# A change to a kernel

A Trainium2 kernel in raw Bass. Each change is traced through the code before it is run; then its result is given, and at the end why.

## The kernel

This version passes the check below. Parts that the changes do not touch are left out, as marked.

~~~python
from contextlib import ExitStack
import concourse.bass as bass
from concourse import mybir
F32 = mybir.dt.float32
ALU = mybir.AluOpType
ACT = mybir.ActivationFunctionType
AX = mybir.AxisListType
P = 128
EPS = 1e-5
LAG = 3
def steps(pairs, groups, chunks):
    last = groups - 1
    out = [("xT", 0), ("xT", 1), ("bind",), ("self_scores", 0), ("xT", 2), ("self_scores", 1), ("self_out", 0),
           ("xT", 3), ("self_scores", 2), ("self_out", 1), ("norm1", 0), ("self_scores", 3), ("ctxT", 0, 0, 0),
           ("self_out", 2), ("norm1", 1), ("x1T", 0), ("ctxT", 0, 0, 1), ("self_out", 3), ("norm1", 2),
           ("x1T", 1), ("wqT", 0), ("wqT", 1), ("norm1", 3), ("x1T", 2), ("wqT", 2), ("wqT", 3), ("columns",),
           ("ctxT", 0, 1, 0), ("x1T", 3), ("ctxT", 0, 1, 1)]
    out += [("q", m) for m in range(4)]
    for m in range(4):
        out += [("g", m), ("c", m)]
    for j in range(pairs):
        out += [("scores", j, 0), ("ctxT", j, last, 0)]
        if j > 0:
            out.append(("norm2", j - 1))
        out.append(("ctxT", j, last, 1))
        out += [("scores", j, g) for g in range(1, groups)]
        out.append(("bias", j))
        if j > 0:
            out.append(("x2T", j - 1))
        if j + 1 < pairs:
            halves = [("ctxT", j + 1, g, h) for g in range(last) for h in range(2)]
        else:
            halves = [("ffn", (0, 1), c) for c in range(chunks)]
            out.append(("proj", (0, 1)))
        for g in range(groups):
            out += [halves.pop(0), ("exp", j, g)]
        out += halves
        if j + 1 == pairs:
            out += [("ffn_sum", (0, 1)), ("pT", j), ("ffn_out", (0, 1)), ("proj", (2,)), ("norm3", 0), ("norm3", 1)]
        else:
            out.append(("pT", j))
        out.append(("attend", j))
    out += [("ffn", (2,), c) for c in range(5)] + [("norm2", 3), ("ffn", (2,), 5), ("x2T", 3)]
    out += [("ffn", (2,), c) for c in range(6, chunks)] + [("ffn_sum", (2,)), ("proj", (3,))]
    out += [("ffn", (3,), 0), ("ffn", (3,), 1), ("ffn_out", (2,))] + [("ffn", (3,), c) for c in range(2, 6)]
    out += [("norm3", 2)] + [("ffn", (3,), c) for c in range(6, chunks)]
    out += [("ffn_sum", (3,)), ("ffn_out", (3,)), ("norm3", 3)]
    return out
def decoder_layer(nc, x, ctx, bv_q, bv_k, bv_v, Wq, bq, Wk, bk, U1, V1, U2, V2, b1, b2, out):
    B, T, D = x.shape
    S = ctx.shape[1]
    H, HD = bv_q.shape
    R = U1.shape[1]
    INTER = U2.shape[0]
    PAIRS = B // 2
    TP = P // 2
    KD = D // P
    KT = 12
    Q = S // KT
    GROUPS = 3
    KG = KT // GROUPS
    GC = KG * Q
    FC = -(-INTER // P)
    FT = INTER - (FC - 1) * P
    RING = 5
    SLOTS = 4
    SELF_SCALE = 4.0 * float(HD) ** -0.5
    X_SCALE = float(D) ** -0.5
    QA = 112
    assert D == 512 and HD == P and H == KD and R == P and Q * KT == S and Q <= P and GC <= 512
    assert PAIRS == 4 and T <= TP
    STEPS = steps(PAIRS, GROUPS, FC)
    es = ExitStack()
    with es:
        def sb(name, shape):
            return es.enter_context(nc.sbuf_tensor(name, shape, F32))
        def ps(name, shape):
            return es.enter_context(nc.psum_tensor(name, shape, F32))
        def sem(name):
            return es.enter_context(nc.semaphore(name))
        ctx_sb = sb("ctx_sb", [P, SLOTS, KT, D])
        ctxT = sb("ctxT", [P, 2, 2, KD, GC])
        prob = sb("prob", [P, KT, Q])
        probT = sb("probT", [P, KT, P])
        X = sb("X", [P, PAIRS, D])
        gT = sb("gT", [P, KD, B, TP])
        u2 = sb("u2", [P, FC, R])
        b2_rows = sb("b2_rows", [P, D])
        shared = sb("shared", [P, 8192 + KD * B * T])
        wkv = shared[:, 0:2048].rearrange("p (k x) -> p k x", k=KD)
        wqT = shared[:, 2048:4096].rearrange("p (k x) -> p k x", k=KD)
        qT = shared[:, 4096:6144].rearrange("p (k b t) -> p k b t", k=KD, b=B)
        x1T = shared[:, 6144:6144 + KD * B * T].rearrange("p (k b t) -> p k b t", k=KD, b=B)
        NMAX = 4 * T
        v1 = shared[:, 0:2 * INTER]
        at = 2 * INTER
        x2T = shared[:, at:at + KD * B * T].rearrange("p (k n) -> p k n", k=KD)
        at += KD * B * T
        prT = shared[:, at:at + NMAX]
        at += NMAX
        act = shared[:, at:at + FC * NMAX].rearrange("p (c n) -> p c n", c=FC)
        at += FC * NMAX
        gate = shared[:, at:at + 2 * NMAX].rearrange("p (a n) -> p a n", a=2)
        at += 2 * NMAX
        tanh = shared[:, at:at + 2 * NMAX].rearrange("p (a n) -> p a n", a=2)
        at += 2 * NMAX
        u1 = shared[:, at:at + KD * R].rearrange("p (k r) -> p k r", k=KD)
        at += KD * R
        v2 = shared[:, at:at + D]
        at += D
        assert at <= 8192 + KD * B * T
        zT = sb("zT", [P, 2, 2, TP])
        early = ctx_sb[:, SLOTS - 1].rearrange("p k x -> p (k x)")
        wq = early[:, 0:2048].rearrange("p (k x) -> p k x", k=KD)
        xT = early[:, 2048:3072].rearrange("p (a h t) -> p a h t", a=2, h=H)
        kqT = early[:, 3072:4096].rearrange("p (a h t) -> p a h t", a=2, h=H)
        selfp = early[:, 4096:5120].rearrange("p (a h t) -> p a h t", a=2, h=H)
        val = early[:, 5120:6144].rearrange("p (a n) -> p a n", a=2)
        ident = sb("ident", [P, P])
        mask = sb("mask", [P, P])
        NROW = 2 * KD + 2 * FC
# ... lines 122 to 146 left out
        psS = ps("psS", [P, GROUPS, 512])
# ... lines 148 to 153 left out
        ctx_in = [[sem(f"ctx_in{s}_{g}") for g in range(GROUPS)] for s in range(SLOTS)]
# ... lines 155 to 164 left out
        val_ready = sem("val_ready")
        tanh_ready = sem("tanh_ready")
        selfp_ready = sem("selfp_ready")
        var_ready = sem("var_ready")
        rstd_ready = sem("rstd_ready")
        x1_ready = sem("x1_ready")
        x2_ready = sem("x2_ready")
        x2b_ready = sem("x2b_ready")
        q_ready, c_ready, g_ready = sem("q_ready"), sem("c_ready"), sem("g_ready")
        scored = sem("scored")
        bias_ready = sem("bias_ready")
        exp_ready = sem("exp_ready")
        attended = sem("attended")
        turn_full = [sem("turn_full_act"), sem("turn_full_dve")]
        turned = [sem("turned_act"), sem("turned_dve")]
        worked = sem("worked")
        v_bound = sem("v_bound")
        summed = sem("summed")
        self_added = sem("self_added")
# ... lines 184 to 191 left out
        FFN_COUNT = {g: i for i, g in enumerate(((0, 1), (2,), (3,)))}
        turn_of, work_of = {}, {}
# ... lines 194 to 197 left out
        for s in STEPS:
# ... lines 199 to 210 left out
            if read is not None:
# ... lines 212 to 222 left out
                for d in done:
                    work_bank.append(len(job_read) % RING)
                    job_read.append((read, d))
        def turn(n):
            return ring[:, turn_bank[n]]
        def work(n):
            return ring[:, work_bank[n]]
        def wait_turned(eng, first, count=1):
            for e in range(2):
                counts = [c for by, c in turn_by[first:first + count] if by == e]
                if counts:
                    eng.wait_ge(turned[e], counts[-1])
        def wait_turn_full(eng, n):
            e, count = turn_by[n]
            eng.wait_ge(turn_full[e], count)
        def turned_into(step, i):
            n = turn_of[step] + i
# ... lines 240 to 245 left out
                return wqT[:, :, m * P:(m + 1) * P], bank.rearrange("p (k t) -> p k t", k=KD)
            if kind in ("x1T", "x2T"):
                src = bank.rearrange("p (k b t) -> p k b t", k=KD, b=2)[:, :, :, 0:T]
                p = step[1]
                if kind == "x1T":
                    return x1T[:, :, 2 * p:2 * p + 2, :], src
                return x2T[:, :, 2 * T * p:2 * T * (p + 1)].rearrange("p k (b t) -> p k b t", b=2), src
            if kind == "ctxT":
                _, j, g, h = step
                return ctxT[:, (GROUPS * j + g) % 2, h, i, :], bank[:, 0:GC]
            return probT[0:Q, KG * i:KG * i + KG, :], bank[0:Q].rearrange("p (k t) -> p k t", k=KG)
        def columns(group):
            return len(group) * 2 * T
        def wait_x(eng, p):
            if p < 2:
                eng.wait_ge(x_in[0], 32)
            else:
                eng.wait_ge(x_in[1], 32)
            if p == 3:
                eng.wait_ge(x_in[2], 32)
        def piece(c):
            return P if c < FC - 1 else FT
        block = es.enter_context(nc.Block())
        @block.sync
        def _(sp):
            def load_x(h, p0, count, rows_):
                src = bass.AP(tensor=x.tensor, offset=(2 * p0 + h) * T * D,
                              ap=[[D, rows_], [2 * T * D, count], [1, D]])
                sp.dma_start(X[h * TP:h * TP + rows_, p0:p0 + count, :], src).then_inc(x_in[p0 // 2 + p0 // 3], 16)
            load_x(0, 0, 2, TP)
            load_x(1, 0, 2, TP)
            load_x(0, 2, 2, TP)
            load_x(1, 2, 1, TP)
            load_x(1, 3, 1, T)
            sp.dma_start(X[TP + T:P, PAIRS - 1, :], x[0, 0:TP - T, :]).then_inc(x_in[2], 16)
            def load_ctx(b, g):
                slot = b % SLOTS
                if b >= SLOTS:
                    sp.wait_ge(attended, GROUPS * (b // 2 - SLOTS // 2) + g + 1)
                v = ctx[b].rearrange("(q k) x -> q k x", k=KT)
                ks = slice(KG * g, KG * g + KG)
                for q0, q1 in ((0, QA), (QA, Q)):
                    sp.dma_start(ctx_sb[q0:q1, slot, ks, :], v[q0:q1, ks, :]).then_inc(ctx_in[slot][g], 16)
            for g in range(GROUPS):
                for b in range(2):
                    load_ctx(b, g)
                if g == 0:
                    sp.dma_start(wq, Wq.rearrange("(k p) x -> p k x", p=P)).then_inc(wq_in, 16)
                    sp.wait_ge(rows_zero, 1)
                    sp.dma_start(rows[0:KD, :], bq.rearrange("(k p) -> k p", p=P)).then_inc(rows_in, 16)
                    sp.dma_start(rows[KD:2 * KD, :], bk.rearrange("(k p) -> k p", p=P)).then_inc(rows_in, 16)
                    for h in range(2):
                        r, o = 2 * KD + h * FC, h * INTER
# ... lines 299 to 302 left out
                if g == 1:
                    sp.dma_start(wkv, Wk.rearrange("(k p) x -> p k x", p=P)).then_inc(wk_in, 16)
                    sp.dma_start(b2_rows[:, :], b2.rearrange("(a n) -> a n", a=1).to_broadcast([P, D])).then_inc(b2_in, 16)
            n = work_of[("self_out", PAIRS - 1)]
            for g in range(GROUPS):
                load_ctx(2, g)
                if g == 0:
                    sp.wait_ge(worked, n + 1)
                    n = turn_of[("wqT", KD - 1)]
                    wait_turn_full(sp, n)
                load_ctx(3, g)
            sp.dma_start(u2[:, 0:FC - 1, :], U2[0:(FC - 1) * P].rearrange("(c p) r -> p c r", p=P)).then_inc(u_in, 16)
            sp.dma_start(u2[0:FT, FC - 1, :], U2[(FC - 1) * P:INTER]).then_inc(u_in, 16)
            n = work_of[("g", KD - 1)]
            sp.wait_ge(worked, n + 1)
            sp.dma_start(v1, V1).then_inc(v1_in, 16)
            sp.dma_start(u1, U1.rearrange("(k p) r -> p k r", p=P)).then_inc(u_in, 16)
            sp.dma_start(v2, V2).then_inc(u_in, 16)
            for j in range(SLOTS // 2, PAIRS):
                for g in range(GROUPS):
                    load_ctx(2 * j, g)
                    load_ctx(2 * j + 1, g)
            for p in range(PAIRS):
                sp.wait_ge(y_ready, p + 1)
                for h in range(2):
                    sp.dma_start(out[2 * p + h], X[h * TP:h * TP + T, p, :]).then_inc(out_sem, 16)
            sp.wait_ge(out_sem, 16 * B)
        @block.gpsimd
        def _(pool):
            chained = [0]
            def link(ins):
                chained[0] += 1
                ins.then_inc(pool_chain, 1)
                pool.wait_ge(pool_chain, chained[0])
# ... lines 337 to 353 left out
            norms = 0
            def inverse_deviation(layer, p):
                nonlocal norms
                norms += 1
                pool.wait_ge(var_ready, norms)
                link(nc.gpsimd.tensor_scalar(veps[:, layer, p:p + 1], mv[:, layer, p, 1:2], EPS, None, ALU.add))
                nc.gpsimd.tensor_tensor(rstd[:, layer, p:p + 1], veps[:, layer, p:p + 1], mhalf[:, :],
                                        ALU.pow).then_inc(rstd_ready, 1)
# ... lines 362 to 385 left out
        def _(sc):
# ... lines 387 to 389 left out
            def empty_turns(step, count):
                for i in range(count):
                    n = turn_of[step] + i
                    if turn_by[n][0] == 0:
                        wait_turn_full(sc, n)
                        o, src = turned_into(step, i)
                        nc.scalar.activation(o, src, ACT.Copy).then_inc(turned[0], 1)
            for step in STEPS:
                kind = step[0]
                if kind == "xT":
# ... lines 400 to 404 left out
                    if p == 0:
                        sc.wait_ge(qkc_ready, 1)
                    for h in range(H):
                        nc.scalar.activation(kqT[:, p % 2, h, :], turn(turn_of[step])[:, h * P:(h + 1) * P],
                                             ACT.Copy, scale=qkc[:, h:h + 1]).then_inc(kq_ready, 1)
                elif kind == "bind":
                    sc.wait_ge(v_bound, 1)
                    nc.scalar.activation(v_rows[:, :], psA[:, :], ACT.Copy).then_inc(v_rows_ready, 1)
                elif kind in ("wqT", "x1T"):
                    empty_turns(step, 1)
                elif kind == "x2T":
                    if step[1] == 0:
                        sc.wait_ge(v1_in, 16)
                    empty_turns(step, 1)
                elif kind == "ctxT":
                    _, j, g, h = step
                    n = GROUPS * j + g
                    if n >= 2 and h == 0:
                        sc.wait_ge(scored, n - 1)
                    empty_turns(step, KD)
                elif kind == "pT":
                    if step[1] >= 1:
                        sc.wait_ge(attended, GROUPS * step[1])
                    empty_turns(step, GROUPS)
                elif kind == "self_scores":
                    p, n = step[1], work_of[step]
                    sc.wait_ge(worked, n + 1)
                    if p >= 2:
                        m = work_of[("self_out", p - 2)]
                        sc.wait_ge(worked, m + 1)
                    nc.scalar.activation(selfp[:, p % 2], work(n).rearrange("p (h t) -> p h t", h=H),
                                         ACT.Tanh, scale=0.5 * SELF_SCALE).then_inc(tanh_ready, 1)
                elif kind == "q":
                    m, n = step[1], work_of[step]
                    sc.wait_ge(worked, n + 1)
                    if m == 0:
                        sc.wait_ge(consts, 3)
                        sc.wait_ge(cols_ready, 1)
                    nc.scalar.activation(qT[:, m, :, 0:T],
                                         work(n)[:, 0:B * T].rearrange("p (b t) -> p b t", b=B),
                                         ACT.Identity, bias=cols[:, m:m + 1]).then_inc(q_ready, 1)
                elif kind == "g":
                    m, n = step[1], work_of[step]
                    sc.wait_ge(worked, n + 1)
                    nc.scalar.activation(gT[:, m, :, 0:T],
                                         work(n)[:, 0:B * T].rearrange("p (b t) -> p b t", b=B),
                                         ACT.Copy).then_inc(g_ready, 1)
                elif kind == "exp":
                    _, j, g = step
                    if g == 0:
                        sc.wait_ge(bias_ready, j + 1)
                    if g == 0 and j >= 1:
                        wait_turn_full(sc, turn_of[("pT", j - 1)] + GROUPS - 1)
                        wait_turn_full(sc, turn_of[("pT", j - 1)] + GROUPS - 2)
                    nc.scalar.activation(prob[:, KG * g:KG * g + KG, :],
                                         psS[:, g, 0:GC].rearrange("p (k q) -> p k q", k=KG),
                                         ACT.Exp, bias=bias[:, :], scale=X_SCALE,
                                         accum_out=den[:, g:g + 1]).then_inc(exp_ready, 1)
                elif kind == "proj":
                    n, N = work_of[step], columns(step[1])
                    sc.wait_ge(worked, n + 1)
                    nc.scalar.activation(prT[:, 0:N], work(n)[:, 0:N], ACT.Copy).then_inc(pr_ready, 1)
                elif kind == "ffn":
                    _, group, c = step
                    n, N, f = work_of[step], columns(group), piece(step[2])
                    i = FFN_COUNT[group] * FC + c
                    sc.wait_ge(worked, n + 1)
                    if i >= 2:
                        sc.wait_ge(act_ready, i - 1)
                    nc.scalar.activation(tanh[0:f, i % 2, 0:N], work(n)[0:f, 0:N], ACT.Tanh,
                                         bias=hcols[0:f, c:c + 1], scale=0.5)
                    nc.scalar.activation(gate[0:f, i % 2, 0:N], work(n)[0:f, 0:N], ACT.Identity,
                                         bias=cols[0:f, 2 * KD + c:2 * KD + c + 1]).then_inc(gate_ready, 1)
                elif kind == "ffn_sum":
                    group = step[1]
                    sc.wait_ge(summed, FFN_COUNT[group] + 1)
                    nc.scalar.activation(zT[:, 0:len(group), :, 0:T],
                                         psZ[:, 0:columns(group)].rearrange("p (a b t) -> p a b t", b=2, t=T),
                                         ACT.Copy, scale=0.5).then_inc(z_ready, 1)
        @block.tensor
        def _(pe):
            jobs = [0]
            def next_bank():
                if jobs[0] >= RING:
                    pe.wait_ge(*job_read[jobs[0] - RING])
                jobs[0] += 1
                return ring[:, (jobs[0] - 1) % RING]
            pe.wait_ge(consts, 1)
            def inner_sum(group, c):
                i, N, f = FFN_COUNT[group] * FC + c, columns(group), piece(c)
                pe.wait_ge(act_ready, i + 1)
                if c == 0:
                    if FFN_COUNT[group] == 0:
                        pe.wait_ge(exp_ready, GROUPS * (PAIRS - 1) + 1)
                    else:
                        pe.wait_ge(z_ready, FFN_COUNT[group])
                mm = pe.matmul(psZ[:, 0:N], u2[0:f, c, :], act[0:f, c, 0:N], start=(c == 0), stop=(c == FC - 1))
                if c == FC - 1:
                    mm.then_inc(summed, 1)
            for step in STEPS:
                kind = step[0]
                if kind == "xT":
# ... lines 507 to 509 left out
                    for h in range(H):
                        mm = pe.transpose(bank[:, h * P:(h + 1) * P], X[:, p, h * P:(h + 1) * P], ident[:, :])
                    mm.then_inc(turn_full[turn_by[n][0]], 1)
                elif kind == "bind":
                    bank = next_bank()
# ... lines 515 to 522 left out
                elif kind == "self_scores":
# ... lines 524 to 526 left out
                    for h in range(H):
                        mm = pe.matmul(bank[:, h * P:(h + 1) * P], kqT[:, p % 2, h, :], xT[:, p % 2, h, :],
                                       start=True, stop=True)
                    mm.then_inc(worked, 1)
                elif kind == "self_out":
                    p, n = step[1], work_of[step]
# ... lines 533 to 535 left out
                    for h in range(H):
                        mm = pe.matmul(bank[:, h * P:(h + 1) * P], selfp[:, p % 2, h, :],
                                       val[:, p % 2, h * P:(h + 1) * P], start=True, stop=True)
                    mm.then_inc(worked, 1)
                elif kind == "wqT":
                    m, n = step[1], turn_of[step]
# ... lines 542 to 544 left out
                    for k in range(KD):
                        mm = pe.transpose(bank[:, k * P:(k + 1) * P], wq[:, m, k * P:(k + 1) * P], ident[:, :])
                    mm.then_inc(turn_full[turn_by[n][0]], 1)
                elif kind in ("x1T", "x2T"):
                    p, n = step[1], turn_of[step]
                    pe.wait_ge(x1_ready if kind == "x1T" else x2_ready, p + 1)
                    bank = next_bank()
                    for k in range(KD):
                        mm = pe.transpose(bank[:, k * P:(k + 1) * P], X[:, p, k * P:(k + 1) * P], ident[:, :])
                    mm.then_inc(turn_full[turn_by[n][0]], 1)
                elif kind == "q":
                    m, n = step[1], work_of[step]
                    if m == 0:
                        wait_turned(pe, turn_of[("x1T", PAIRS - 2)], 1)
                        wait_turned(pe, turn_of[("x1T", PAIRS - 1)], 1)
                    bank = next_bank()
                    for k in range(KD):
                        mm = pe.matmul(bank[:, 0:B * T], wqT[:, k, m * P:(m + 1) * P],
                                       x1T[:, k, :, :].rearrange("p b t -> p (b t)"), start=(k == 0), stop=(k == KD - 1))
                    mm.then_inc(worked, 1)
                elif kind == "c":
                    p, n = step[1], work_of[step]
                    bank = next_bank()
                    for k in range(KD):
                        mm = pe.matmul(bank[:, 0:1], qT[:, k, 2 * p:2 * p + 2, :].rearrange("p b t -> p (b t)"),
                                       cols[:, KD + k:KD + k + 1], start=(k == 0), stop=(k == KD - 1))
                    mm.then_inc(worked, 1)
                elif kind == "g":
                    m, n = step[1], work_of[step]
                    if m == 0:
                        pe.wait_ge(wk_in, 16)
                    bank = next_bank()
                    for k in range(KD):
                        if m == 0:
                            pe.wait_ge(q_ready, k + 1)
                        mm = pe.matmul(bank[:, 0:B * T], wkv[:, k, m * P:(m + 1) * P], qT[:, k, :, 0:T],
                                       start=(k == 0), stop=(k == KD - 1))
                    mm.then_inc(worked, 1)
                elif kind == "ctxT":
                    _, j, g, h = step
                    b = 2 * j + h
                    pe.wait_ge(ctx_in[b % SLOTS][g], 32 * (b // SLOTS + 1))
                    for kd in range(KD):
                        n = turn_of[step] + kd
                        bank = next_bank()
                        for k in range(KG):
                            mm = pe.transpose(bank[:, k * Q:(k + 1) * Q],
                                              ctx_sb[0:Q, b % SLOTS, KG * g + k, kd * P:(kd + 1) * P],
                                              ident[0:Q, 0:Q])
                        mm.then_inc(turn_full[turn_by[n][0]], 1)
                elif kind == "scores":
                    _, j, g = step
                    if j == 0 and g == 0:
                        pe.wait_ge(g_ready, KD)
                    if j >= 1:
                        pe.wait_ge(exp_ready, GROUPS * (j - 1) + g + 1)
                        if g == GROUPS - 1:
                            pe.wait_ge(att_added, j)
                    wait_turned(pe, turn_of[("ctxT", j, g, 0)], KD)
                    wait_turned(pe, turn_of[("ctxT", j, g, 1)], KD)
                    for kd in range(KD):
                        for h in range(2):
                            mm = pe.matmul(psS[h * TP:(h + 1) * TP, g, 0:GC], gT[:, kd, 2 * j + h, :],
                                           ctxT[:, (GROUPS * j + g) % 2, h, kd, :],
                                           start=(kd == 0), stop=(kd == KD - 1))
                    mm.then_inc(scored, 1)
                elif kind == "pT":
                    j = step[1]
                    for g in range(GROUPS):
                        n = turn_of[step] + g
                        pe.wait_ge(exp_ready, GROUPS * j + g + 1)
                        bank = next_bank()
                        for k in range(KG):
                            mm = pe.transpose(bank[0:Q, k * P:(k + 1) * P], prob[:, KG * g + k, :], ident[:, :])
                        mm.then_inc(turn_full[turn_by[n][0]], 1)
                elif kind == "attend":
                    j = step[1]
                    for g in range(GROUPS):
                        wait_turned(pe, turn_of[("pT", j)] + g)
                        for k in range(KG * g, KG * g + KG):
                            for h in range(2):
                                mm = pe.matmul(psA[h * TP:(h + 1) * TP, :], probT[0:Q, k, h * TP:(h + 1) * TP],
                                               ctx_sb[0:Q, (2 * j + h) % SLOTS, k, :],
                                               start=(k == 0), stop=(k == KT - 1))
                        mm.then_inc(attended, 1)
                elif kind == "proj":
                    group = step[1]
                    n, N = work_of[step], columns(group)
                    if group[0] == 0:
                        pe.wait_ge(u_in, 16 * 4)
                        pe.wait_ge(v1_in, 16)
                    for p in group:
                        wait_turned(pe, turn_of[("x2T", p)])
                    bank = next_bank()
                    for k in range(KD):
                        mm = pe.matmul(bank[:, 0:N], u1[:, k, :], x2T[:, k, 2 * T * group[0]:2 * T * group[0] + N], start=(k == 0), stop=(k == KD - 1))
                    mm.then_inc(worked, 1)
                elif kind == "ffn":
                    _, group, c = step
# ... lines 644 to 664 left out
        def _(ve):
            chained = [0]
            def link(ins):
                chained[0] += 1
                ins.then_inc(dve_chain, 1)
                ve.wait_ge(dve_chain, chained[0])
            nc.vector.memset(rows[:, :], 0.0).then_inc(rows_zero, 1)
            ve.wait_ge(bv_in, 48)
            link(nc.vector.tensor_scalar(sign, bv, 0.0, 2.0, ALU.is_ge, ALU.mult))
            link(nc.vector.scalar_tensor_tensor(out=bound, in0=sign, scalar=-1.0, in1=bv, op0=ALU.add, op1=ALU.mult,
                                                accum_out=asum[:, :]))
            link(nc.vector.tensor_scalar(bound, sign, -1.0, asum[:, :], ALU.add, ALU.mult))
            link(nc.vector.scalar_tensor_tensor(out=bound, in0=bound, scalar=1.0 / HD, in1=bv,
                                                op0=ALU.mult, op1=ALU.subtract))
            nc.vector.tensor_tensor(bv, bound, bv, ALU.add).then_inc(bound_ready, 1)
            def empty_turns(step, count):
                for i in range(count):
                    n = turn_of[step] + i
                    if turn_by[n][0] == 1:
                        wait_turn_full(ve, n)
                        o, src = turned_into(step, i)
                        nc.vector.tensor_copy(o, src).then_inc(turned[1], 1)
            norms = {}
            def moments(layer, p):
                norms[(layer, p)] = len(norms) + 1
                link(nc.vector.bn_stats(stats[:, layer, p, :], X[:, p, :]))
                nc.vector.bn_aggr(mv[:, layer, p, :], stats[:, layer, p, :]).then_inc(var_ready, 1)
            def normalize(layer, p):
                ve.wait_ge(rstd_ready, norms[(layer, p)])
                return nc.vector.tensor_scalar(X[:, p, :], X[:, p, :], mv[:, layer, p, 0:1], rstd[:, layer, p:p + 1],
                                               ALU.subtract, ALU.mult)
            for step in STEPS:
                kind = step[0]
                if kind == "bind":
                    ve.wait_ge(worked, work_of[step] + 1)
                    link(nc.vector.tensor_copy(bcols[:, :], work(work_of[step])[:, 0:3 * H]))
                    nc.vector.tensor_tensor(qkc[:, :], bcols[:, H:2 * H], bcols[:, 2 * H:3 * H],
                                            ALU.mult).then_inc(qkc_ready, 1)
                elif kind == "columns":
                    ve.wait_ge(worked, work_of[step] + 1)
                    link(nc.vector.tensor_copy(cols[:, :], work(work_of[step])[:, 0:NROW]))
                    nc.vector.tensor_scalar(hcols[:, :], cols[:, 2 * KD:NROW], 0.5, None, ALU.mult).then_inc(cols_ready, 1)
                elif kind in ("wqT", "x1T"):
                    empty_turns(step, 1)
                elif kind == "x2T":
                    if step[1] == 0:
                        ve.wait_ge(v1_in, 16)
                    empty_turns(step, 1)
                elif kind == "ctxT":
                    _, j, g, h = step
                    n = GROUPS * j + g
                    if n >= 2 and h == 0:
                        ve.wait_ge(scored, n - 1)
                    empty_turns(step, KD)
                elif kind == "pT":
                    if step[1] >= 1:
                        ve.wait_ge(attended, GROUPS * step[1])
                    empty_turns(step, GROUPS)
                elif kind == "self_scores":
                    p, n = step[1], work_of[step]
                    if p == 0:
                        ve.wait_ge(consts, 2)
                    ve.wait_ge(tanh_ready, p + 1)
                    nc.vector.scalar_tensor_tensor(
                        out=selfp[:, p % 2], in0=selfp[:, p % 2], scalar=1.0,
                        in1=mask[:, :].rearrange("p (a t) -> p a t", a=1).to_broadcast([P, H, P]),
                        op0=ALU.add, op1=ALU.mult).then_inc(selfp_ready, 1)
                elif kind == "self_out":
                    p, n = step[1], work_of[step]
                    ve.wait_ge(worked, n + 1)
                    ve.wait_ge(val_ready, p + 1)
                    nc.vector.tensor_tensor(X[:, p, :], work(n), X[:, p, :], ALU.add).then_inc(self_added, 1)
                    ve.wait_ge(self_added, p + 1)
                    moments(0, p)
                elif kind == "norm1":
                    normalize(0, step[1]).then_inc(x1_ready, 1)
                elif kind == "c":
                    p, n = step[1], work_of[step]
                    ve.wait_ge(worked, n + 1)
                    nc.vector.tensor_copy(c_sb[:, p:p + 1], work(n)[:, 0:1]).then_inc(c_ready, 1)
                    if p == PAIRS - 1:
                        ve.wait_ge(c_ready, PAIRS)
                elif kind == "scores":
                    _, j, g = step
                    ve.wait_ge(scored, GROUPS * j + g + 1)
                    last = nc.vector.reduce_max(top[:, g:g + 1], psS[:, g, 0:GC], AX.X)
                    if g == GROUPS - 1:
# ... lines 752 to 758 left out
                elif kind == "attend":
                    j = step[1]
                    ve.wait_ge(exp_ready, GROUPS * (j + 1))
                    link(nc.vector.reduce_sum(dsum[:, :], den[:, :], AX.X))
                    link(nc.vector.reciprocal(rden[:, :], dsum[:, :]))
                    ve.wait_ge(attended, GROUPS * (j + 1))
                    nc.vector.scalar_tensor_tensor(out=X[:, j, :], in0=psA[:, :], scalar=rden[:, :],
                                                   in1=X[:, j, :], op0=ALU.mult, op1=ALU.add).then_inc(att_added, 1)
                    ve.wait_ge(att_added, j + 1)
                    moments(1, j)
                elif kind == "norm2":
# ... lines 770 to 794 left out
_INS = ['x', 'ctx_4096', 'L0_attn_bv_q', 'L0_attn_bv_k', 'L0_attn_bv_v', 'L0_xattn_Wq', 'L0_xattn_bq', 'L0_xattn_Wk',
        'L0_xattn_bk', 'L0_ffn_U1', 'L0_ffn_V1', 'L0_ffn_U2', 'L0_ffn_V2', 'L0_ffn_b1', 'L0_ffn_b2']
def kernel(**inputs):
# ... lines 798 to 803 left out
    for name in _INS:
        a = _np.ascontiguousarray(inputs[name])
        arrays[f"in_{name}_dram"] = a
        args.append(nc.dram_tensor(f"in_{name}_dram", a.shape, _mybir.dt.from_np(a.dtype), kind="ExternalInput").ap())
    shape = inputs['x'].shape
    out = nc.dram_tensor("out_dram", shape, _mybir.dt.from_np(_np.dtype('float32')), kind="ExternalOutput").ap()
# ... lines 810 to 813 left out
~~~

## The check

Each version is built for the chip and then run in the instruction-level simulator with its race detector on. The run must end, and the outputs must be finite and agree with the reference within bounds. A version can fail by a data race, a semaphore race, a deadlock, NaN or inf, wrong values, a read of memory that it has not written, or a refusal by the build. The simulator fills memory that was never written with NaN and refuses most reads of bytes that still belong to an earlier tile. The race detector takes semaphore waits and drains, with what follows from them, as order. Queue order serves between TensorE's matmuls and transposes, except in the row-tile case below; on another engine it does not order a compute instruction's write after an earlier compute instruction's read, whatever the distance. It also counts as data races, when nothing orders them, two engines on one PSUM bank and 32-partition quadrant, reads included; two matmuls from different row tiles of one tiling mode into one bank and quadrant; and two Pool instructions in which different Q7 cores both read or both write the same 16 partitions, the cores being counted from each operand's start partition. A wait on an engine's compute instruction covers its earlier compute instructions. Most reads of SBUF or PSUM bytes last written under another tensor's name are refused, padding included.

## Change 1, to the kernel above

~~~diff
--- before.py
+++ after.py
@@ -19,26 +19,29 @@
     for m in range(4):
         out += [("g", m), ("c", m)]
     for j in range(pairs):
-        out += [("scores", j, 0), ("ctxT", j, last, 0)]
-        if j > 0:
-            out.append(("norm2", j - 1))
-        out.append(("ctxT", j, last, 1))
+        out.append(("scores", j, 0))
+        if j == 0:
+            out += [("ctxT", j, last, 0), ("ctxT", j, last, 1)]
+        else:
+            out += [("cross", j, last, 0), ("cross", j, last, 1), ("norm2", j - 1)]
         out += [("scores", j, g) for g in range(1, groups)]
         out.append(("bias", j))
         if j > 0:
             out.append(("x2T", j - 1))
         if j + 1 < pairs:
-            halves = [("ctxT", j + 1, g, h) for g in range(last) for h in range(2)]
+            halves = [("ctxT", j + 1, 0, h) for h in range(2)]
         else:
             halves = [("ffn", (0, 1), c) for c in range(chunks)]
             out.append(("proj", (0, 1)))
         for g in range(groups):
-            out += [halves.pop(0), ("exp", j, g)]
-        out += halves
+            out += halves[g:g + 1] + [("exp", j, g)]
+            if g == 0 and j + 1 < pairs:
+                out.append(("cross", j + 1, 1, 0))
+        out += halves[groups:]
         if j + 1 == pairs:
             out += [("ffn_sum", (0, 1)), ("pT", j), ("ffn_out", (0, 1)), ("proj", (2,)), ("norm3", 0), ("norm3", 1)]
         else:
-            out.append(("pT", j))
+            out += [("pT", j), ("cross", j + 1, 1, 1)]
         out.append(("attend", j))
     out += [("ffn", (2,), c) for c in range(5)] + [("norm2", 3), ("ffn", (2,), 5), ("x2T", 3)]
     out += [("ffn", (2,), c) for c in range(6, chunks)] + [("ffn_sum", (2,)), ("proj", (3,))]
@@ -60,6 +63,9 @@
     GROUPS = 3
     KG = KT // GROUPS
     GC = KG * Q
+    BL = 32
+    NB = -(-GC // BL)
+    BR = P // BL
     FC = -(-INTER // P)
     FT = INTER - (FC - 1) * P
     RING = 5
@@ -79,7 +85,7 @@
         def sem(name):
             return es.enter_context(nc.semaphore(name))
         ctx_sb = sb("ctx_sb", [P, SLOTS, KT, D])
-        ctxT = sb("ctxT", [P, 2, 2, KD, GC])
+        ctxT = sb("ctxT", [P, 2, 2, KD, NB * BL])
         prob = sb("prob", [P, KT, Q])
         probT = sb("probT", [P, KT, P])
         X = sb("X", [P, PAIRS, D])
@@ -96,6 +102,12 @@
         at = 2 * INTER
         x2T = shared[:, at:at + KD * B * T].rearrange("p (k n) -> p k n", k=KD)
         at += KD * B * T
+        u1 = shared[:, at:at + KD * R].rearrange("p (k r) -> p k r", k=KD)
+        at += KD * R
+        v2 = shared[:, at:at + D]
+        at += D
+        blocks = shared[:, at:at + 2 * NB * P].rearrange("p (a n x) -> p a n x", a=2, n=NB)
+        assert at + 2 * NB * P <= 8192 + KD * B * T
         prT = shared[:, at:at + NMAX]
         at += NMAX
         act = shared[:, at:at + FC * NMAX].rearrange("p (c n) -> p c n", c=FC)
@@ -104,10 +116,6 @@
         at += 2 * NMAX
         tanh = shared[:, at:at + 2 * NMAX].rearrange("p (a n) -> p a n", a=2)
         at += 2 * NMAX
-        u1 = shared[:, at:at + KD * R].rearrange("p (k r) -> p k r", k=KD)
-        at += KD * R
-        v2 = shared[:, at:at + D]
-        at += D
         assert at <= 8192 + KD * B * T
         zT = sb("zT", [P, 2, 2, TP])
         early = ctx_sb[:, SLOTS - 1].rearrange("p k x -> p (k x)")
@@ -171,6 +179,8 @@
         x2_ready = sem("x2_ready")
         x2b_ready = sem("x2b_ready")
         q_ready, c_ready, g_ready = sem("q_ready"), sem("c_ready"), sem("g_ready")
+        blocks_in = [sem("blocks_in0"), sem("blocks_in1")]
+        crossed = sem("crossed")
         scored = sem("scored")
         bias_ready = sem("bias_ready")
         exp_ready = sem("exp_ready")
@@ -252,8 +262,10 @@
                 return x2T[:, :, 2 * T * p:2 * T * (p + 1)].rearrange("p k (b t) -> p k b t", b=2), src
             if kind == "ctxT":
                 _, j, g, h = step
-                return ctxT[:, (GROUPS * j + g) % 2, h, i, :], bank[:, 0:GC]
+                return ctxT[:, (GROUPS * j + g) % 2, h, i, 0:GC], bank[:, 0:GC]
             return probT[0:Q, KG * i:KG * i + KG, :], bank[0:Q].rearrange("p (k t) -> p k t", k=KG)
+        def spread(row, piece):
+            return row.rearrange("p (x k) -> p k x", k=KD)[:, piece]
         def columns(group):
             return len(group) * 2 * T
         def wait_x(eng, p):
@@ -263,6 +275,7 @@
                 eng.wait_ge(x_in[1], 32)
             if p == 3:
                 eng.wait_ge(x_in[2], 32)
+        CROSS = [s for s in STEPS if s[0] == "cross"]
         def piece(c):
             return P if c < FC - 1 else FT
         block = es.enter_context(nc.Block())
@@ -282,10 +295,25 @@
                 slot = b % SLOTS
                 if b >= SLOTS:
                     sp.wait_ge(attended, GROUPS * (b // 2 - SLOTS // 2) + g + 1)
-                v = ctx[b].rearrange("(q k) x -> q k x", k=KT)
+                v = ctx[b, GC * g:GC * g + GC].rearrange("(q k) x -> q k x", k=KG)
                 ks = slice(KG * g, KG * g + KG)
                 for q0, q1 in ((0, QA), (QA, Q)):
-                    sp.dma_start(ctx_sb[q0:q1, slot, ks, :], v[q0:q1, ks, :]).then_inc(ctx_in[slot][g], 16)
+                    sp.dma_start(ctx_sb[q0:q1, slot, ks, :], v[q0:q1]).then_inc(ctx_in[slot][g], 16)
+            def load_blocks(step):
+                _, j, g, h = step
+                i = CROSS.index(step)
+                if i >= 2:
+                    sp.wait_ge(crossed, KD * (i - 1))
+                row = (2 * j + h) * S + GC * g
+                full = NB if step != CROSS[-1] else NB - 1
+                for r in range(BR):
+                    src = bass.AP(tensor=ctx.tensor, offset=row * D + P * r, ap=[[D, BL], [BL * D, full], [1, P]])
+                    sp.dma_start(blocks[BL * r:BL * r + BL, h, 0:full, :], src).then_inc(blocks_in[h], 16)
+                if full < NB:
+                    left = GC - full * BL
+                    src = ctx[2 * j + h, S - left:S].rearrange("r (i x) -> i r x", x=P)
+                    for r in range(BR):
+                        sp.dma_start(blocks[BL * r:BL * r + left, h, full, :], src[r]).then_inc(blocks_in[h], 16)
             for g in range(GROUPS):
                 for b in range(2):
                     load_ctx(b, g)
@@ -313,15 +341,25 @@
                 load_ctx(3, g)
             sp.dma_start(u2[:, 0:FC - 1, :], U2[0:(FC - 1) * P].rearrange("(c p) r -> p c r", p=P)).then_inc(u_in, 16)
             sp.dma_start(u2[0:FT, FC - 1, :], U2[(FC - 1) * P:INTER]).then_inc(u_in, 16)
-            n = work_of[("g", KD - 1)]
+            n = work_of[("c", PAIRS - 1)]
             sp.wait_ge(worked, n + 1)
+            load_blocks(CROSS[0])
+            load_blocks(CROSS[1])
             sp.dma_start(v1, V1).then_inc(v1_in, 16)
             sp.dma_start(u1, U1.rearrange("(k p) r -> p k r", p=P)).then_inc(u_in, 16)
             sp.dma_start(v2, V2).then_inc(u_in, 16)
+            load_blocks(CROSS[2])
+            load_blocks(CROSS[3])
             for j in range(SLOTS // 2, PAIRS):
-                for g in range(GROUPS):
+                for g in range(GROUPS - 1):
                     load_ctx(2 * j, g)
                     load_ctx(2 * j + 1, g)
+                load_blocks(CROSS[4 * j - 4])
+                load_blocks(CROSS[4 * j - 3])
+                load_ctx(2 * j, GROUPS - 1)
+                load_ctx(2 * j + 1, GROUPS - 1)
+                load_blocks(CROSS[4 * j - 2])
+                load_blocks(CROSS[4 * j - 1])
             for p in range(PAIRS):
                 sp.wait_ge(y_ready, p + 1)
                 for h in range(2):
@@ -456,12 +494,15 @@
                     if g == 0 and j >= 1:
                         wait_turn_full(sc, turn_of[("pT", j - 1)] + GROUPS - 1)
                         wait_turn_full(sc, turn_of[("pT", j - 1)] + GROUPS - 2)
+                    order = "p (q k) -> p k q" if ("cross", j, g, 0) in CROSS else "p (k q) -> p k q"
                     nc.scalar.activation(prob[:, KG * g:KG * g + KG, :],
-                                         psS[:, g, 0:GC].rearrange("p (k q) -> p k q", k=KG),
+                                         psS[:, g, 0:GC].rearrange(order, k=KG),
                                          ACT.Exp, bias=bias[:, :], scale=X_SCALE,
                                          accum_out=den[:, g:g + 1]).then_inc(exp_ready, 1)
                 elif kind == "proj":
                     n, N = work_of[step], columns(step[1])
+                    if step[1][0] == 0:
+                        sc.wait_ge(crossed, KD * len(CROSS))
                     sc.wait_ge(worked, n + 1)
                     nc.scalar.activation(prT[:, 0:N], work(n)[:, 0:N], ACT.Copy).then_inc(pr_ready, 1)
                 elif kind == "ffn":
@@ -577,7 +618,7 @@
                     for k in range(KD):
                         if m == 0:
                             pe.wait_ge(q_ready, k + 1)
-                        mm = pe.matmul(bank[:, 0:B * T], wkv[:, k, m * P:(m + 1) * P], qT[:, k, :, 0:T],
+                        mm = pe.matmul(bank[:, 0:B * T], spread(wkv[:, k, :], m), qT[:, k, :, 0:T],
                                        start=(k == 0), stop=(k == KD - 1))
                     mm.then_inc(worked, 1)
                 elif kind == "ctxT":
@@ -589,7 +630,7 @@
                         bank = next_bank()
                         for k in range(KG):
                             mm = pe.transpose(bank[:, k * Q:(k + 1) * Q],
-                                              ctx_sb[0:Q, b % SLOTS, KG * g + k, kd * P:(kd + 1) * P],
+                                              spread(ctx_sb[0:Q, b % SLOTS, KG * g + k, :], kd),
                                               ident[0:Q, 0:Q])
                         mm.then_inc(turn_full[turn_by[n][0]], 1)
                 elif kind == "scores":
@@ -600,12 +641,16 @@
                         pe.wait_ge(exp_ready, GROUPS * (j - 1) + g + 1)
                         if g == GROUPS - 1:
                             pe.wait_ge(att_added, j)
-                    wait_turned(pe, turn_of[("ctxT", j, g, 0)], KD)
-                    wait_turned(pe, turn_of[("ctxT", j, g, 1)], KD)
+                    by_blocks = ("cross", j, g, 0) in CROSS
+                    if not by_blocks:
+                        wait_turned(pe, turn_of[("ctxT", j, g, 0)], KD)
+                        wait_turned(pe, turn_of[("ctxT", j, g, 1)], KD)
                     for kd in range(KD):
                         for h in range(2):
+                            if by_blocks:
+                                pe.wait_ge(crossed, KD * CROSS.index(("cross", j, g, h)) + kd + 1)
                             mm = pe.matmul(psS[h * TP:(h + 1) * TP, g, 0:GC], gT[:, kd, 2 * j + h, :],
-                                           ctxT[:, (GROUPS * j + g) % 2, h, kd, :],
+                                           ctxT[:, (GROUPS * j + g) % 2, h, kd, 0:GC],
                                            start=(kd == 0), stop=(kd == KD - 1))
                     mm.then_inc(scored, 1)
                 elif kind == "pT":
@@ -716,6 +761,16 @@
                     if n >= 2 and h == 0:
                         ve.wait_ge(scored, n - 1)
                     empty_turns(step, KD)
+                elif kind == "cross":
+                    _, j, g, h = step
+                    if h == 0:
+                        ve.wait_ge(scored, GROUPS * j + g - 1)
+                    loads = BR * (CROSS.index(step) // 2 + 1) + (BR if step == CROSS[-1] else 0)
+                    ve.wait_ge(blocks_in[h], 16 * loads)
+                    by_piece = blocks[:, h].rearrange("p n (r k) -> p k n r", k=KD)
+                    for kd in range(KD):
+                        nc.vector.transpose(ctxT[:, (GROUPS * j + g) % 2, h, kd, :].rearrange("p (n r) -> p n r", r=BL),
+                                            by_piece[:, kd]).then_inc(crossed, 1)
                 elif kind == "pT":
                     if step[1] >= 1:
                         ve.wait_ge(attended, GROUPS * step[1])
~~~

### Trace

1. Hunks in the diff's order.
- `steps`: for j ≥ 1 the two `ctxT` steps of group 2 become `cross`, and group 1 becomes `cross` too. Group 0 keeps `ctxT`.
- Constants: BL=32, NB=ceil(GC/32), BR=4. `ctxT` rows widen to NB*BL.
- `shared`: `u1` and `v2` move forward. `blocks` is new and overlays `prT`, `act`, `gate`, `tanh`.
- Semaphores `blocks_in[2]` and `crossed` are new. `turned_into` writes columns 0:GC only.
- `spread` takes feature columns 4x+piece. `CROSS` lists the cross steps.
- SP: `load_ctx` uses a row order inside each group. `load_blocks` is new, and SP waits for `c` 3 instead of `g` 3.
- ACT: the exp reading order changes, and `proj` waits for `crossed`.
- PE: `g`, `ctxT` and `scores` change operands. `scores` waits for `crossed` on block groups.
- DVE: the new `cross` step does transposes.

2. Sizes. S is not printed. QA=112 < Q ≤ 128, so Q=125 serves as an example: GC=500, NB=16, 512 columns. `ctxT` grows from 32000 to 32768 bytes per partition. The growth is 768 bytes. The total cannot be formed, because declarations are left out.

3. The CROSS list by hand. j=0 gives (1,1,0),(1,1,1). j=1 gives (1,2,0),(1,2,1),(2,1,0),(2,1,1). j=2 gives (2,2,0),(2,2,1),(3,1,0),(3,1,1). j=3 gives (3,2,0),(3,2,1). There are 12 entries, and h equals index mod 2, so `blocks_in[h]` sees every second entry. Index 0 waits for 4 loads and index 6 for 16. Index 11 waits for 4*6+4=28, and its h=1 loads are 5*4+4+4=28. The counts agree.

4. Does a block load leave DRAM? Group 2 of batch b reads rows 1000 to 1511, so 12 rows come from batch b+1. Only batch 7 would overrun. CROSS[-1] is batch 7, group 2, and takes `full = NB - 1` plus 20 rows from `S - left`. Its block 15 keeps older data on 12 partitions per quadrant. Those bytes were written under `shared` by index 9, and they land in `ctxT` columns 500:512, which `scores` cuts off with `0:GC`. Nothing unwritten is read.

5. Do the values match? The DVE transpose works on 32x32 blocks, as the Trainium skill's VectorE page states. `by_piece[:, kd]` gives x = 4r'+kd. Output partition 32R+r', column 32n+i therefore holds row 32n+i, feature 128R+4r'+kd = 4p+kd. `spread(wkv, m)` gives `gT` the same feature 4p+m, and `spread(ctx_sb, kd)` does so for the `ctxT` groups. `c` reads `qT` and `cols`, which are unaffected. Column 4q+k of a block group is read as `(q k)`, and `load_ctx` places row GC*g+4q+k at q, KG*g+k. The probabilities align with `ctx_sb`.

6. Could the queues lock? `load_blocks` i waits for `crossed` ≥ 4(i-1), the end of entry i-2. Entry 3 waits for 8, given by (1,1,1) before DVE's `attend` 0. `load_ctx(4,0)` then waits for `attended` 1. Entries 4 and 5 wait for 12 and 16, given early in j=1. Entries 6 and 7 wait for 20 and 24, given by (2,1,0) and (2,1,1) in j=1. `load_ctx(6,0)` waits for `attended` 4, from `attend` 1, which needs no later load. Entry 11 waits for 40, given by (3,1,1). `scores(j,2)` waits for both `cross(j,2,*)`, which DVE runs before it handles `scores(j,1)`. No cycle appears.

7. Overlay of `shared`. `blocks` can cover `qT` and `x1T`. Their last PE readers are `c` and `q`, and SP now waits for `worked` of `c` 3. At the end ACT's `proj` waits for `crossed` ≥ 48 before writing `prT`. `gate` and `tanh` follow on ACT, and the writer of `act` needs `gate_ready`, which follows that wait (its own line is left out). The fit assertion needs 2*INTER+5120 ≤ 8192 with NB=16, so INTER ≤ 1536, which is not printed. No fault is shown here.

8. Reuse of `ctxT`. `cross(1,1,0)` has n=4 and waits for `scored` ≥ 3, the readers of n=2. `cross(1,2,0)` has n=5 and waits for 4. `cross(3,2,0)` has n=11 and waits for 10. PE waits for `crossed` per kd: (1,1,1), kd=3 needs 4*1+4=8, the last transpose of entry 1. Closed by `pe.wait_ge(crossed, ...)`.

9. Waits that went with the removed steps. In the `ctxT` branch PE ran `pe.wait_ge(ctx_in[b % SLOTS][g], 32 * (b // SLOTS + 1))` before reading `ctx_sb`. `attend` relied on it, having only `wait_turned(pe, turn_of[("pT", j)] + g)` in front of matmuls reading `ctx_sb[0:Q, (2 * j + h) % SLOTS, k, :]`. For j ≥ 1 the groups 1 and 2 no longer have a `ctxT` step. Does another line wait on their `ctx_in`?

10. Take j=1, g=1, h=0. SP issues `load_ctx(2, 1)`, which writes `ctx_sb` slot 2, k=4..7, and increments `ctx_in[2][1]` to 32. PE's only j=1 context waits are `ctx_in[2][0]` and `ctx_in[3][0]`, from group 0. `scores(1,1)` waits for `crossed`. `pT` waits for `exp_ready`. `attend` then reads k=4..7 of slot 2. DVE's `cross` waits for `blocks_in[h]` and, for h=0, for `scored`, and ACT waits for nothing of `ctx_in`. The `attend` branch is printed whole.

11. Can `blocks_in` stand in, since its DMAs follow `load_ctx(2, 1)` on SP? The Trainium skill's DMA page says completion is not FIFO per issuing engine, and that a later k = 1 DMA's full count says nothing about an earlier k = 16 DMA's other 15 engines. The chain `blocks_in` → DVE → `crossed` → PE orders the block loads. No `ctx_in` wait orders the read in `attend` after the DMA write.

12. A middle and a last trip. For j=2, batch 4, group 1 reloads slot 0 after `attended` ≥ 2 and raises `ctx_in[0][1]` to 64. PE waited there only for 32, in `ctxT` (0,1,0). For j=3, batch 6, group 2 reloads slot 2, and `ctx_in[2][2]` is waited on by nobody. No `ctx_in` wait orders that reload after the first load's write of the same bytes. The missing `ctx_in` wait recurs in every later pair.

13. Forecast. Values, counts, the queue cycle and the overlay hold on the printed lines. The lost `ctx_in` wait before `attend` 1 is present on every schedule, even if the bytes usually arrive early, so the race detector should report a DMA write against a PE read of `ctx_sb`. The remaining doubts are the build's view of SBUF space and of the strided transpose operand, and whether the detector credits queue order between DMAs.

Verdict before the run: it fails with a data race (chance of passing: 13 in 100).

### Result

The version failed with a semaphore race.

~~~text
SemaphoreRace: The program ends on core 0 but no engine of the core is ordered after these semaphore increments. Wait for each on core 0 before the program ends (a plain Pool drain also waits for Pool's own DMAs):
  semaphore $111 ctx_in0_1: SP (I-126) (incremented it to 64)
  semaphore $112 ctx_in0_2: SP (I-142) (incremented it to 64)
  semaphore $114 ctx_in1_1: SP (I-129) (incremented it to 64)
  semaphore $115 ctx_in1_2: SP (I-145) (incremented it to 64)
  semaphore $117 ctx_in2_1: SP (I-87) (incremented it to 32), SP (I-163) (incremented it to 48), SP (I-164) (incremented it to 64)
  semaphore $118 ctx_in2_2: SP (I-91) (incremented it to 32), SP (I-179) (incremented it to 48), SP (I-180) (incremented it to 64)
  semaphore $120 ctx_in3_1: SP (I-89) (incremented it to 32), SP (I-166) (incremented it to 48), SP (I-167) (incremented it to 64)
  semaphore $121 ctx_in3_2: SP (I-93) (incremented it to 32), SP (I-182) (incremented it to 48), SP (I-183) (incremented it to 64)
~~~

## Trying a fix

Steps 9 to 12 found it. `ctx_in0_1` to `ctx_in1_2` end at 64 with PE waiting only for 32; `ctx_in2_1` to `ctx_in3_2` reach 32 and 64 with no wait. `attend` must wait for both halves wherever `cross` replaced `ctxT`.

~~~diff
--- before.py
+++ after.py
@@ -667,4 +667,7 @@
                     for g in range(GROUPS):
                         wait_turned(pe, turn_of[("pT", j)] + g)
+                        if ("cross", j, g, 0) in CROSS:
+                            for b in (2 * j, 2 * j + 1):
+                                pe.wait_ge(ctx_in[b % SLOTS][g], 32 * (b // SLOTS + 1))
                         for k in range(KG * g, KG * g + KG):
                             for h in range(2):
~~~

PE now waits for 32 on slots 2 and 3 at j=1, 64 on slots 0 and 1 at j=2, and 64 on slots 2 and 3 at j=3, before reading and before `attended` releases the slot. Every such load needs only an earlier `attend`, so no queue cycle appears. The remaining risk is a hidden fault: the values through the strided `nc.vector.transpose`, or an order once supplied by the removed `ctxT` steps in left-out lines. Chance of passing: 82 in 100.

The patched version passed the check.

The pass confirms that the waits in `attend` order PE after the reported increments and that the queues still end; the patched version was not run on a chip. It cures the fault and keeps the whole change. "Every such load needs only an earlier `attend`" is false: `load_ctx(4, 2)` also queues behind `load_blocks`, whose waits are for `crossed` 12 and 16.

## Why change 1 failed

The message gives the deciding rule: before the program ends, some engine must be ordered after each DMA's semaphore increment. Before the change, PE's `ctxT` wait supplied that for every batch and group, and `attend` inherited it through PE's own order.

The trace in hindsight. Step 13 went wrong in the class: "the race detector should report a DMA write against a PE read of `ctx_sb`". It took a data race for the first report and never asked what the unobserved increments meant by themselves.

Step 12 already held the evidence: a wait only for 32 where the count reaches 64, and a semaphore that "is waited on by nobody". Following SP's tail to `sp.wait_ge(out_sem, 16 * B)` would have shown that it collects only the stores before the program ends. The check names a semaphore race as a class of its own beside the data race.

The message names no DMA write against a PE read of `ctx_sb`. The patched version does not have the reported gap. The recounted loads and `crossed` thresholds in steps 3, 6 and 8 hold.

To carry over. When a change replaces a step that held the wait on a DMA's semaphore, check that every remaining reader of the loaded buffer is still ordered after the full count, by its own wait or through another engine's. Check also that some engine is ordered after the semaphore's last increments before the program ends, since this checker may report that.
